# A change to a kernel

A Trainium2 kernel in Tile for eight cores. Each change is traced through the code before it is run; then its result is given, and at the end why.

## The inputs

From the reference program:

~~~python
kernel_name = 'mk_xattn_ffn_d1_seqx_r4_ca4cc9'
~~~

The reference program's inputs, by name, type and shape, before any split over the cores:

~~~text
x: bfloat16 [2, 512, 256]
ctx_1024: bfloat16 [2, 1024, 256]
L0_xattn_W_Q: bfloat16 [256, 256]
L0_xattn_b_Q: bfloat16 [256]
L0_xattn_W_K: bfloat16 [256, 256]
L0_xattn_b_K: bfloat16 [256]
L0_xattn_W_V: bfloat16 [256, 256]
L0_xattn_b_V: bfloat16 [256]
L0_xattn_W_O: bfloat16 [256, 256]
L0_xattn_b_O: bfloat16 [256]
L0_ffn_router_w: bfloat16 [8, 256]
L0_ffn_router_bias: bfloat16 [8]
L0_ffn_sw1: bfloat16 [256, 512]
L0_ffn_sw3: bfloat16 [256, 512]
L0_ffn_sw2: bfloat16 [512, 256]
L0_ffn_ew1: bfloat16 [8, 256, 256]
L0_ffn_ew2: bfloat16 [8, 256, 256]
~~~

## The kernel

This version passes the check below. Lines that stand in the diff are not repeated here, as marked.

~~~python
import numpy as np
from concourse import bass, mybir
from concourse.libnrt import PhysicalAddress, get_dma_mask_from_physical, logical_to_physical_core_id
BF = mybir.dt.bfloat16
FH = mybir.dt.float16
F32 = mybir.dt.float32
I32 = mybir.dt.int32
ACT = mybir.ActivationFunctionType
ALU = mybir.AluOpType
# ... lines 10 to 15 stand in the diff
D = 256
FK = 2 * D
FV = 2 * H * DV
GROUPS = [list(range(8))]
BOUND_SQ = (4.0 * 60.0) ** 2
def input_shard_spec():
    return {
        "x": ("core_a", ("core_b", "hbm"), None),
        "ctx_1024": ("core_a", ("core_b", "hbm"), None),
    }
def arm_phys(arm, r):
    base = arm.logical - arm.logical % 8
    phys = logical_to_physical_core_id(base + r, arm.node_id_4)
    return PhysicalAddress.from_phys(phys, node_id=arm.node_id_4)
def kernel(tc, ins, outs):
    nc = tc.nc
    out = outs[0]
    x = ins["x"][0]
    ctx = ins["ctx_1024"][0]
    W = {k: ins["L0_xattn_W_" + k] for k in "QKVO"}
    bias = {k: ins["L0_xattn_b_" + k] for k in "QKVO"}
    rw, rb = ins["L0_ffn_router_w"], ins["L0_ffn_router_bias"]
    sw1, sw3, sw2 = ins["L0_ffn_sw1"], ins["L0_ffn_sw3"], ins["L0_ffn_sw2"]
    ew1, ew2 = ins["L0_ffn_ew1"], ins["L0_ffn_ew2"]
    with (
        tc.sbuf_pool(name="sb", bufs=1) as sb,
        tc.sbuf_pool(name="wk", bufs=2) as wk,
        tc.psum_pool(name="pss", bufs=2) as pss,
        tc.psum_pool(name="psw", bufs=3) as psw,
        tc.psum_pool(name="psa", bufs=1) as psa,
    ):
        gath = [sb.tile([P, 3, D], BF, name="gath0"), sb.tile([P, 4, D], BF, name="gath1")]
        final = sb.tile([P, D], BF, name="final")
        ko = sb.tile([P, FK], BF, name="ko")
        vo = sb.tile([P, FV], BF, name="vo")
        kp = sb.tile([P, 3, FK], BF, name="kp")
        vp = sb.tile([P, 3, FV], BF, name="vp")
        body(tc, nc, sb, wk, pss, psw, psa, gath, final, ko, vo, kp, vp, x, ctx, W, bias,
             rw, rb, sw1, sw3, sw2, ew1, ew2)
        nc.sync.dma_start(out[0, 0:P, :], final[:])
        nc.scalar.dma_start(out[0, P:4 * P, :].rearrange("(r p) d -> p r d", p=P), gath[0][:])
        nc.sync.dma_start(out[1].rearrange("(r p) d -> p r d", p=P), gath[1][:])
def body(tc, nc, sb, wk, pss, psw, psa, gath, final, ko, vo, kp, vp, x, ctx, W, bias,
         rw, rb, sw1, sw3, sw2, ew1, ew2):
    order = tc.manual_schedule(engines={ET.PE, ET.Activation, ET.DVE, ET.Pool})
    with order:
        x_sb = sb.tile([P, D], BF, name="x_sb")
        ctxn = sb.tile([P, 2, D], BF, name="ctxn")
        wn = {k: sb.tile([P, 2, D], BF, name="wn" + k) for k in "QKVO"}
        def wload(eng, k):
# ... lines 66 to 72 stand in the diff
        wload(nc.scalar, "K")
        with nc.allow_non_contiguous_dma(reason="small bias columns"):
            nc.sync.dma_start(bk[:], bias["K"].rearrange("(c p) -> p c", p=P))
            nc.sync.dma_start(bq[:], bias["Q"].rearrange("(c p) -> p c", p=P))
        wload(nc.sync, "V")
        nc.scalar.preload_act_table_set("natural_log_exp_and_others")
        scr = sb.tile([P, P], BF, name="scr")
        nc.vector.memset(scr[:], 0.0)
        eps = sb.tile([P, 1], F32, name="eps")
        nc.vector.memset(eps[:], 1e-5)
        ident = sb.tile([P, P], BF, name="ident")
        nc.gpsimd.memset(ident[:], 1.0)
        nc.gpsimd.affine_select(ident[:], ident[:], pattern=[[1, P]], compare_op=ALU.is_equal,
                                fill=0.0, base=0, channel_multiplier=-1)
        hm = sb.tile([P, 8], BF, name="hm")
        nc.gpsimd.memset(hm[:], 1.0)
        nc.gpsimd.affine_select(hm[:], hm[:], pattern=[[-DK, 8]], compare_op=ALU.is_ge,
                                fill=0.0, base=0, channel_multiplier=1)
        nc.gpsimd.affine_select(hm[:], hm[:], pattern=[[DK, 8]], compare_op=ALU.is_ge,
                                fill=0.0, base=DK - 1, channel_multiplier=-1)
        hmf = sb.tile([P, 8, P], BF, name="hmf")
        nc.vector.tensor_copy(hmf[:], hm[:].unsqueeze(2).to_broadcast([P, 8, P]))
        idh = sb.tile([P, P], FH, name="idh")
        nc.gpsimd.tensor_copy(idh[:], ident[:])
        kvo_v = vo[:].rearrange("p (k h d) -> p k h d", k=2, h=H)
        nc.gpsimd.memset(kvo_v[:, :, :, DK:DV], 1.0)
# ... lines 99 to 106 stand in the diff
        rb_b = sb.tile([P, 8], BF, name="rb_b")
        nc.gpsimd.dma_start(rb_b[:], rb.rearrange("(o d) -> o d", o=1).to_broadcast([P, 8]))
        sw1_sb = sb.tile([P, 2, 512], BF, name="sw1_sb")
        sw3_sb = sb.tile([P, 2, 512], BF, name="sw3_sb")
        sw2_sb = sb.tile([P, 4, D], BF, name="sw2_sb")
        ew1_sb = sb.tile([P, 8, 2, D], BF, name="ew1_sb")
        ew2_sb = sb.tile([P, 8, 2, D], BF, name="ew2_sb")
        wload(nc.sync, "O")
        nc.sync.dma_start(sw1_sb[:], sw1.rearrange("(k p) h -> p k h", p=P))
        nc.sync.dma_start(sw3_sb[:], sw3.rearrange("(k p) h -> p k h", p=P))
        def transposes(dst, src, idt):
            nc.tensor.transpose(dst, src, idt)
        def dummy(n):
            ps = pss.tile([P, 4, P], F32, name="ps_d", tag="s")
            for _ in range(n):
                nc.tensor.matmul(ps[:], lhsT=scr[:], rhs=scr[:].unsqueeze(1).to_broadcast([P, 4, P]),
                                 start=True, stop=True)
        wT = {k: sb.tile([P, 2, D], BF, name="wT" + k) for k in "QKV"}
        def wtrans(k):
            ps = pss.tile([P, 2, D], BF, name="ps_wv", tag="s") if k == "V" else psw.tile([P, 2, D], BF, name="ps_wt", tag="w")
            for oc in range(2):
                for ic in range(2):
                    nc.tensor.transpose(ps[:, ic, oc * P:(oc + 1) * P], wn[k][:, oc, ic * P:(ic + 1) * P], ident[:])
            return ps
        dummy(6)
        st = sb.tile([P, 6], F32, name="st")
        mv = sb.tile([P, 2], F32, name="mv")
        rs = sb.tile([P, 1], F32, name="rs")
        nc.vector.bn_stats(st[:], x_sb[:])
        nc.vector.bn_aggr(mv[:], st[:])
        nc.scalar.activation(rs[:], mv[:, 1:2], ACT.Ln, bias=eps[:], scale=1.0)
        nc.scalar.activation(rs[:], rs[:], ACT.Exp, bias=0.0, scale=-0.5)
        nc.scalar.copy(wT["Q"][:], wtrans("Q")[:])
        xn = sb.tile([P, D], FH, name="xn")
        nc.vector.tensor_scalar(xn[:], x_sb[:], mv[:, 0:1], rs[:], op0=ALU.subtract, op1=ALU.mult)
        psc = psw.tile([P, 2, D], BF, name="ps_ct", tag="w")
        for ic in range(2):
            for j in range(2):
                nc.tensor.transpose(psc[:, ic, j * P:(j + 1) * P], ctxn[:, j, ic * P:(ic + 1) * P], ident[:])
        ctxT = sb.tile([P, 2, D], BF, name="ctxT")
        nc.vector.tensor_copy(ctxT[:], psc[:])
        psx = psw.tile([P, 2, P], FH, name="ps_xt", tag="w")
        for ic in range(2):
            nc.tensor.transpose(psx[:, ic, :], xn[:, ic * P:(ic + 1) * P], idh[:])
        xnT = sb.tile([P, 2, P], FH, name="xnT")
        nc.scalar.copy(xnT[:], psx[:])
        nc.vector.tensor_copy(wT["K"][:], wtrans("K")[:])
        def kproj(oc, k0, k1):
            ps = psw.tile([P, k1 - k0], F32, name="ps_k", tag="w")
            for ic in range(2):
                nc.tensor.matmul(ps[:], lhsT=wT["K"][:, ic, oc * P:(oc + 1) * P],
                                 rhs=ctxT[:, ic, k0:k1], start=ic == 0, stop=ic == 1)
            if oc == 0:
                nc.scalar.activation(ko[:, k0:k1], ps[:], ACT.Identity, bias=bk[:, 0:1], scale=1.0)
            else:
                nc.vector.tensor_scalar(ko[:, D:2 * D], ps[:], bk[:, 1:2], None, op0=ALU.add)
        qT = sb.tile([P, 2, P], BF, name="qT")
        psq = psw.tile([P, 2, P], F32, name="ps_q", tag="w")
        for oc in range(2):
            for ic in range(2):
                nc.tensor.matmul(psq[:, oc, :], lhsT=wT["Q"][:, ic, oc * P:(oc + 1) * P],
                                 rhs=xnT[:, ic, :], start=ic == 0, stop=ic == 1)
            nc.scalar.activation(qT[:, oc, :], psq[:, oc, :], ACT.Identity, bias=bq[:, oc:oc + 1], scale=1.0)
# ... lines 170 to 179 stand in the diff
        qblock(0, 1)
        nc.vector.tensor_copy(wT["V"][:], psv_t[:])
        qblock(1, 0)
        qblock(1, 1)
        def kslot(s):
# ... lines 185 to 211 stand in the diff
        for j in range(2):
# ... lines 213 to 219 stand in the diff
        xl = sb.tile([P, D], BF, name="xl")
        stb = sb.tile([P, 6], F32, name="stb")
        mvb = sb.tile([P, 2], F32, name="mvb")
        cmat = sb.tile([P, 2, D], BF, name="cmat")
        woc = sb.tile([P, 2, D], FH, name="woc")
        woT = sb.tile([P, 2, D], BF, name="woT")
        rwT = sb.tile([P, 2, 8], BF, name="rwT")
        rbt = sb.tile([P, 8], F32, name="rbt")
        iota8 = sb.tile([P, 8], F32, name="iota8")
        onesv = sb.tile([P, P], BF, name="onesv")
        ones1 = sb.tile([P, P], BF, name="ones1")
        def prep_pool():
            nc.gpsimd.memset(cmat[:], -1.0 / D)
            for c in range(2):
                nc.gpsimd.affine_select(cmat[:, c, :], cmat[:, c, :], pattern=[[1, D]], compare_op=ALU.not_equal,
                                        fill=1.0 - 1.0 / D, base=-c * P, channel_multiplier=-1)
            nc.gpsimd.memset(onesv[:], 1.0 / D)
            nc.gpsimd.memset(ones1[:], 1.0)
            nc.gpsimd.iota(iota8[:], pattern=[[1, 8]], base=0, channel_multiplier=0,
                           allow_small_or_imprecise_dtypes=True)
        prep_pool()
        for arm in tc.SwitchCoreId([ET.Pool], n=512):
            rank = arm.logical % 8
            grp = rank - rank % 4
            for i, (own, peer) in enumerate(((ko, kp), (vo, vp))):
                for d in range(1, 4):
                    dst = arm_phys(arm, grp + (rank + d) % 4)
                    mask = get_dma_mask_from_physical(arm.pa.phys, dst.phys)
                    cc.remote_dma(peer[:, d - 1, :], own[:], remote_sem=cc.sems[3 * i + d - 1],
                                  pid=dst.pnc, routing_id=dst.rid, dma_engine_mask=mask)
            for i, peer in enumerate((kp, vp)):
                for s in range(3):
                    src = arm_phys(arm, grp + (rank - s - 1) % 4)
                    m = get_dma_mask_from_physical(src.phys, arm.pa.phys)
                    cc.wait_inc(cc.sems[3 * i + s], bin(m).count("1"), acquire=[peer[:, s, :]])
        kv_cc.__exit__(None, None, None)
        for g in gath:
            nc.gpsimd.memset(g[:], 0.0)
        with tc.collective(replica_groups=GROUPS, shared_outs=[g[:] for g in gath], sems=2, stream="gather") as cc:
            nc.sync.dma_start(sw2_sb[:], sw2.rearrange("(k p) h -> p k h", p=P))
            nc.gpsimd.tensor_tensor(xb[:], x_sb[:], bo_b[:], op=ALU.add)
            for s in range(3):
                nc.gpsimd.tensor_copy(ew1_sb[0:1, 0, 0, s:s + 1], vp[0:1, s, 0:1])
            nc.gpsimd.tensor_copy(ew2_sb[0:1, 0, 0, 0:1], vp[0:1, 2, 0:1])
            for t, src in ((ew1_sb, ew1), (ew2_sb, ew2)):
                nc.sync.dma_start(t[:].rearrange("p e k h -> p (e k) h"), src.rearrange("e (k p) h -> p (e k) h", p=P))
            def prep_a():
                nc.vector.bn_stats(stb[:], xb[:])
                nc.vector.bn_aggr(mvb[:], stb[:])
                nc.gpsimd.tensor_scalar(xbc[:], xb[:], mvb[:, 0:1], None, op0=ALU.subtract)
# ... lines 270 to 280 stand in the diff
            def prep_c():
                ps = psw.tile([P, 2, 8], BF, name="ps_rw", tag="w")
                for c in range(2):
                    nc.tensor.transpose(ps[:, c, :], rwn[:, c * P:(c + 1) * P], ident[0:8, 0:8])
                nc.vector.tensor_scalar(rwT[:], ps[:], -1.0, None, op0=ALU.mult)
                nc.vector.scalar_tensor_tensor(rbt[:], iota8[:], -(2.0 ** -22), rb_b[:], op0=ALU.mult, op1=ALU.add)
            def prep_d(oc):
                if oc == 0:
# ... lines 289 to 295 stand in the diff
            kmx = sb.tile([P, 2, 5], F32, name="kmx")
            sqs = {}
            def norm_sq(s):
                w = P if s == 4 else D
                sq = wk.tile([P, 2, D], BF, name="sqn", bufs=2)
                sh = wk.tile([P, 2, P], BF, name="sqh", bufs=2)
                sqs[s] = so = wk.tile([P, 2, P // 2], BF, name="sqo", bufs=5)
                if s == 4:
                    nc.vector.tensor_copy(blk[:].rearrange("p (h i) -> p h i", h=8), hmf[:, :, 0:DK])
                    kk = qT[:]
                else:
                    kk = kslot(s).rearrange("p (a b) -> p a b", a=2)
                nc.vector.tensor_tensor(sq[:, :, 0:w], kk, kk, op=ALU.mult)
                if s == 4:
                    nc.vector.tensor_tensor(so[:], sq[:, :, 0:w // 2], sq[:, :, w // 2:w], op=ALU.max)
                else:
                    nc.vector.tensor_tensor(sh[:], sq[:, :, 0:w // 2], sq[:, :, w // 2:w], op=ALU.max)
                    nc.vector.tensor_tensor(so[:], sh[:, :, 0:w // 4], sh[:, :, w // 4:w // 2], op=ALU.max)
            def norm_max(s):
                ps = psw.tile([P, 2, P // 2], F32, name="ps_n", tag="w")
                nc.tensor.matmul(ps[:], lhsT=blk[:], rhs=sqs[s][:], start=True, stop=True)
                nc.vector.reduce_max(kmx[:, :, s], ps[:], axis=AX.X)
            okc = sb.tile([P, 2], BF, name="okc")
            oki = sb.tile([P, 1], I32, name="oki")
            km = sb.tile([P, 2], F32, name="km")
            nok = [None]
            def flag_a():
                nc.vector.reduce_max(km[:], kmx[:, :, 0:4], axis=AX.X)
                nc.vector.tensor_tensor(km[:], km[:], kmx[:, :, 4], op=ALU.mult)
                nc.vector.tensor_scalar(okc[:], km[:], BOUND_SQ, None, op0=ALU.is_le)
            def flag_b():
                ps = psw.tile([P, 1], F32, name="ps_f", tag="w")
                for c in range(2):
                    nc.tensor.matmul(ps[:], lhsT=ones1[:], rhs=okc[:, c:c + 1], start=c == 0, stop=c == 1)
                nc.vector.tensor_copy(oki[:], ps[:])
            def flag_c():
# ... lines 332 to 374 stand in the diff
                    attn_s = sb.tile([P, H, DK], FH, name="attn_s")
                    tiles = slow_tiles(sb, pss, psw)
# ... lines 377 to 458 stand in the diff
            for m in range(4):
                nc.tensor.matmul(psh[:], lhsT=hsh[:, m, :], rhs=sw2_sb[:, m, :], start=m == 0, stop=m == 3)
            fin = psa.tile([P, D], F32, name="fin", tag="a")
            acc = sb.tile([P, D], F32, name="acc")
            for g in range(4):
                hc = wk.tile([P, 2, 2, P], BF, name="hc", bufs=4)
                nc.vector.tensor_tensor(hc[:], hts[g][:],
                                        cbb[:, 2 * g:2 * g + 2, :].unsqueeze(2).to_broadcast([P, 2, 2, P]), op=ALU.mult)
                if g == 3:
                    nc.vector.scalar_tensor_tensor(acc[:], psh[:], rcol, x1[:], op0=ALU.mult, op1=ALU.add)
                for e in range(2):
                    for m in range(2):
                        nc.tensor.matmul(fin[:], lhsT=hc[:, e, m, :], rhs=ew2_sb[:, 2 * g + e, m, :],
                                         start=g == 0 and e == 0 and m == 0, stop=g == 3 and e == 1 and m == 1)
            nc.vector.scalar_tensor_tensor(final[:], fin[:], rec2[:], acc[:], op0=ALU.mult, op1=ALU.add)
            for arm in tc.SwitchCoreId([ET.Pool], n=512):
                rank, dst = arm.logical % 8, arm_phys(arm, 0)
                if rank:
                    g = rank // 4
                    mask = get_dma_mask_from_physical(arm.pa.phys, dst.phys)
                    cc.remote_dma(gath[g][:, rank - 4 if g else rank - 1, :], final[:], remote_sem=cc.sems[g],
                                  pid=dst.pnc, routing_id=dst.rid, dma_engine_mask=mask)
                else:
                    cc.wait_entry_barrier(synchronizes=[])
                    for g, ranks in enumerate((range(1, 4), range(4, 8))):
                        tot = 0
                        for r in ranks:
                            m = get_dma_mask_from_physical(arm_phys(arm, r).phys, dst.phys)
                            tot += bin(m).count("1")
                        cc.wait_inc(cc.sems[g], tot, acquire=[gath[g][:]])
def router(nc, sb, el, rbt, comb):
    s = sb.tile([P, 8], F32, name="r_s")
    sel = sb.tile([P, 8], F32, name="r_sel")
    m8 = sb.tile([P, 8], F32, name="r_m8")
    sm = sb.tile([P, 8], F32, name="r_sm")
    den = sb.tile([P, 1], F32, name="r_den")
    tiny = sb.tile([P, 1], F32, name="r_tiny")
    nc.vector.tensor_scalar(s[:], el[:], 1.0, None, op0=ALU.add)
    nc.vector.reciprocal(s[:], s[:])
    nc.vector.tensor_tensor(sel[:], s[:], rbt[:], op=ALU.add)
    nc.vector.max(m8[:], sel[:])
    nc.vector.scalar_tensor_tensor(sm[:], sel[:], m8[:, 1:2], s[:], op0=ALU.is_ge, op1=ALU.mult, accum_out=den[:])
    nc.vector.tensor_scalar(tiny[:], den[:], 1e-9, None, op0=ALU.is_le)
    nc.vector.tensor_scalar(s[:], s[:], tiny[:], None, op0=ALU.max)
    nc.vector.scalar_tensor_tensor(comb[:], sel[:], m8[:, 1:2], s[:], op0=ALU.is_ge, op1=ALU.mult)
    return den, tiny
def gate_factor(nc, sb, den, tiny):
    rec = sb.tile([P, 1], F32, name="r_rec")
    nc.vector.tensor_scalar(den[:], den[:], 1e-9, None, op0=ALU.add)
    nc.vector.scalar_tensor_tensor(rec[:], tiny[:], 2.0, den[:], op0=ALU.mult, op1=ALU.max)
    nc.vector.reciprocal(rec[:], rec[:])
    return rec
def slow_tiles(sb, pss, psw):
    return {
        "s": pss.tile([P, 4, D], F32, name="sl_s", tag="s"),
        "av": pss.tile([P, DV], F32, name="sl_av", tag="s"),
        "pT": psw.tile([P, 8, P], BF, name="sl_pTp", tag="w"),
# ... lines 516 to 521 stand in the diff
def slow_head(nc, t, qbd, kslot, vslot, ident, attn_s, oc, h):
    ps, pa, mx, rc, pe, pT = t["s"], t["av"], t["mx"], t["rc"], t["p"], t["pTs"]
    qh = qbd[:, oc, bass.ds(h, 1), :].rearrange("p a q -> p (a q)")
    for s in range(4):
        nc.tensor.matmul(ps[:, s, :], lhsT=qh, rhs=kslot(s)[:, oc * D:(oc + 1) * D], start=True, stop=True)
    nc.vector.reduce_max(mx[:], ps[:].rearrange("p s k -> p (s k)"), axis=AX.X)
    nc.vector.tensor_scalar(mx[:], mx[:], -0.25, None, op0=ALU.mult)
    nc.scalar.activation(pe[:].rearrange("p b k -> p (b k)"), ps[:].rearrange("p s k -> p (s k)"), ACT.Exp,
                         bias=mx[:], scale=0.25)
    for b in range(8):
        nc.tensor.transpose(t["pT"][:, b, :], pe[:, b, :], ident[:])
    nc.vector.tensor_copy(pT[:], t["pT"][:])
    for b in range(8):
        s, kb = divmod(b, 2)
        v = vslot(s)[:, kb, oc * 8:(oc + 1) * 8, :]
        nc.tensor.matmul(pa[:], lhsT=pT[:, b, :], rhs=v[:, bass.ds(h, 1), :].rearrange("p a d -> p (a d)"),
                         start=b == 0, stop=b == 7)
    nc.vector.reciprocal(rc[:], pa[:, DK:DV])
    nc.vector.tensor_scalar(attn_s[:, oc * 8:(oc + 1) * 8, :][:, bass.ds(h, 1), :].rearrange("p a d -> p (a d)"),
                            pa[:, 0:DK], rc[:], None, op0=ALU.mult)
~~~

## The check

Each version is built for the chip and then run in the instruction-level simulator with its race detector on. The run must end, and the outputs must be finite and agree with the reference within bounds. A version can fail by a data race, a semaphore race, a deadlock, NaN or inf, wrong values, a read of memory that it has not written, or a refusal by the build. The simulator fills memory that was never written with NaN and refuses most reads of bytes that still belong to an earlier tile. Tile gives a tile its slot at its first write; tiles of one tag take their slots in the order in which the code first writes them, while other ready work may be reordered; a deadlock over slots is found when the kernel is built. The race detector takes semaphore waits and drains, with what follows from them, as order. Queue order serves between TensorE's matmuls and transposes, except in the row-tile case below; on another engine it does not order a compute instruction's write after an earlier compute instruction's read, whatever the distance. It also counts as data races, when nothing orders them, two engines on one PSUM bank and 32-partition quadrant, reads included; two matmuls from different row tiles of one tiling mode into one bank and quadrant; and two Pool instructions in which different Q7 cores both read or both write the same 16 partitions, the cores being counted from each operand's start partition. A wait on an engine's compute instruction covers its earlier compute instructions. Most reads of SBUF or PSUM bytes last written under another tensor's name are refused, padding included.

## Change 1, to the kernel above

~~~diff
--- before.py
+++ after.py
@@ -10,6 +10,7 @@
 AX = mybir.AxisListType
 ET = mybir.EngineType
 P = 128
+Q2 = P // 2
 H = 16
 DK = 16
 DV = DK + 1
@@ -66,7 +67,6 @@
             eng.dma_start(wn[k][:], W[k].rearrange("(n p) d -> p n d", p=P))
         bq = sb.tile([P, 2], BF, name="bq")
         bk = sb.tile([P, 2], BF, name="bk")
-        bv = sb.tile([P, 2], BF, name="bv")
         nc.sync.dma_start(x_sb[:], x[:, :])
         wload(nc.scalar, "Q")
         nc.sync.dma_start(ctxn[:], ctx.rearrange("(n p) d -> p n d", p=P))
@@ -99,8 +99,8 @@
         kv_cc = tc.collective(replica_groups=GROUPS, shared_outs=[kp[:], vp[:]], sems=6)
         cc = kv_cc.__enter__()
         bo_b = sb.tile([P, D], BF, name="bo_b")
-        with nc.allow_non_contiguous_dma(reason="small bias columns"):
-            nc.gpsimd.dma_start(bv[:], bias["V"].rearrange("(c p) -> p c", p=P))
+        bv_b = sb.tile([P, D], BF, name="bv_b")
+        nc.gpsimd.dma_start(bv_b[:], bias["V"].rearrange("(o d) -> o d", o=1).to_broadcast([P, D]))
         nc.gpsimd.dma_start(bo_b[:], bias["O"].rearrange("(o d) -> o d", o=1).to_broadcast([P, D]))
         rwn = sb.tile([8, D], BF, name="rwn")
         nc.gpsimd.dma_start(rwn[:], rw[:, :])
@@ -170,10 +170,10 @@
             if oc == 0:
                 kproj(0, 0, P)
         qbd = sb.tile([P, 2, 8, P], BF, name="qbd")
-        def qblock(oc, hh):
-            hs = slice(hh * 4, hh * 4 + 4)
-            nc.vector.tensor_tensor(qbd[:, oc, hs, :], qT[:, oc:oc + 1, :].to_broadcast([P, 4, P]),
-                                    hmf[:, hs, :], op=ALU.mult)
+        def qblock(oc, a):
+            qs = slice(a * Q2, a * Q2 + Q2)
+            nc.vector.tensor_tensor(qbd[:, oc, :, qs], qT[:, oc:oc + 1, qs].to_broadcast([P, 8, Q2]),
+                                    hmf[:, :, qs], op=ALU.mult)
         kproj(0, P, D)
         psv_t = wtrans("V")
         qblock(0, 0)
@@ -185,27 +185,44 @@
             return ko[:] if s == 0 else kp[:, s - 1, :]
         def vslot(s):
             return (vo[:] if s == 0 else vp[:, s - 1, :]).rearrange("p (k h d) -> p k h d", k=2, h=H)
-        def scores(s, kb, oc, split=None):
-            big = pss.tile([P, 8, P], F32, name="ps_s", tag="s")
-            kt = kslot(s)[:, oc * D + kb * P:oc * D + (kb + 1) * P]
-            halves = [big[:, 0:4, :], big[:, 4:8, :]]
+        def tile_of(s, kb, c):
+            return [(c, 0), (c, 1)] if s == 0 else [(0, c), (1, c)]
+        def scores(s, kb, c, split=None):
+            big = pss.tile([P, 2, 8, Q2], F32, name="ps_s", tag="s")
+            halves = [big[:, 0], big[:, 1]]
             if split:
-                halves[0] = split[0].tile([P, 4, P], F32, name="ps_4", tag=split[1])[:]
-            for hh in range(2):
-                nc.tensor.matmul(halves[hh], lhsT=kt, rhs=qbd[:, oc, hh * 4:hh * 4 + 4, :], start=True, stop=True)
-            n = 4 if split else 8
-            pts = [wk.tile([P, n, P], BF, name=f"pt{n}", bufs=4) for _ in range(8 // n)]
-            for pt, src in zip(pts, halves if split else [big[:]]):
-                nc.scalar.activation(pt[:], src, ACT.Exp, bias=0.0, scale=0.25)
+                halves[0] = split[0].tile([P, 8, Q2], F32, name="ps_4", tag=split[1])[:]
+            def mm(i, rows, hs):
+                oc, a = tile_of(s, kb, c)[i]
+                kt = kslot(s)[:, oc * D + kb * P:oc * D + (kb + 1) * P]
+                nc.tensor.matmul(halves[i][:, hs, :], lhsT=kt[rows], rhs=qbd[rows, oc, hs, a * Q2:(a + 1) * Q2],
+                                 start=True, stop=True)
+            if split:
+                for i in range(2):
+                    mm(i, slice(0, P), slice(0, 8))
+            else:
+                for step in range(2):
+                    for i in range(2):
+                        hh = (step + i) % 2
+                        mm(i, slice(hh * 64, hh * 64 + 64), slice(hh * 4, hh * 4 + 4))
+            if split:
+                pts = [wk.tile([P, 8, Q2], BF, name="pt4", bufs=4)[:] for _ in range(2)]
+                for pt, src in zip(pts, halves):
+                    nc.scalar.activation(pt, src, ACT.Exp, bias=0.0, scale=0.25)
+            else:
+                pt = wk.tile([P, 2, 8, Q2], BF, name="pt8", bufs=4)
+                nc.scalar.activation(pt[:], big[:], ACT.Exp, bias=0.0, scale=0.25)
+                pts = [pt[:, 0], pt[:, 1]]
             return pts
-        def pv(s, kb, oc, pts):
+        def pv(s, kb, c, pts):
             vv = vslot(s)
-            n = 8 // len(pts)
-            for h in range(8):
-                nc.tensor.matmul(av[oc][:, h, :], lhsT=pts[h // n][:, h % n, :], rhs=vv[:, kb, oc * 8 + h, :],
-                                 start=s == 0 and kb == 0 and h == 0, stop=(s == 3 and kb == 1), skip_group_check=True)
+            for (oc, a), pt in zip(tile_of(s, kb, c), pts):
+                for j in range(4):
+                    h = oc * 8 + 2 * j
+                    nc.tensor.matmul(av[a][:, h // 2, :, :], lhsT=pt[:, 2 * j:2 * j + 2, :], rhs=vv[:, kb, h:h + 2, :],
+                                     start=s == 0 and kb == 0 and h == 0, stop=s == 3 and kb == 1, skip_group_check=True)
         pend = [(0, 0, 0, scores(0, 0, 0, (psa, "a")))]
-        av = [psw.tile([P, 8, DV], F32, name="av0", tag="w"), psa.tile([P, 8, DV], F32, name="av1", tag="a")]
+        av = [psw.tile([P, 8, 2, DV], F32, name="av0", tag="w"), psa.tile([P, 8, 2, DV], F32, name="av1", tag="a")]
         kproj(1, 0, D)
         pend.append((0, 1, 0, scores(0, 1, 0)))
         psv = psw.tile([P, 2, D], F32, name="ps_v", tag="w")
@@ -213,7 +230,8 @@
             for ic in range(2):
                 nc.tensor.matmul(psv[:, j, :], lhsT=ctxT[:, ic, j * P:(j + 1) * P],
                                  rhs=wT["V"][:, ic, :], start=ic == 0, stop=ic == 1)
-        nc.vector.tensor_copy(kvo_v[:, :, :, 0:DK], psv[:].rearrange("p j (h d) -> p j h d", h=H))
+        nc.vector.tensor_tensor(kvo_v[:, :, :, 0:DK], psv[:].rearrange("p j (h d) -> p j h d", h=H),
+                                bv_b[:].rearrange("p (o h d) -> p o h d", o=1, h=H).to_broadcast([P, 2, H, DK]), op=ALU.add)
         xb = sb.tile([P, D], F32, name="xb")
         xbc = sb.tile([P, D], F32, name="xbc")
         xh = sb.tile([P, D], BF, name="xh")
@@ -270,11 +288,16 @@
                 nc.gpsimd.tensor_copy(xh[:], xbc[:])
                 nc.gpsimd.tensor_tensor(xl[:], xbc[:], xh[:], op=ALU.subtract)
             pieces = {}
+            wo_p = sb.tile([P, 2, 2, P], BF, name="wo_p")
+            def prep_w():
+                for par in range(2):
+                    nc.vector.tensor_copy(wo_p[:, :, par, :].rearrange("p o (j i) -> p o j i", i=DK),
+                                          wn["O"][:].rearrange("p o (j a i) -> p o j a i", a=2, i=DK)[:, :, :, par, :])
             def prep_b(jc, oc):
                 if oc == 0:
                     pieces["wo"] = psw.tile([P, D], F32, name="ps_wo", tag="w")
                 ps = pieces["wo"]
-                nc.tensor.matmul(ps[:], lhsT=wn["O"][:, oc, jc * P:(jc + 1) * P], rhs=cmat[:, oc, :],
+                nc.tensor.matmul(ps[:], lhsT=wo_p[:, oc, jc, :], rhs=cmat[:, oc, :],
                                  start=oc == 0, stop=oc == 1)
                 if oc == 1:
                     nc.vector.tensor_copy(woc[:, jc, :], ps[:])
@@ -289,7 +312,7 @@
                     pieces["wt"] = psw.tile([P, 2, D], BF, name="ps_wt", tag="w")
                 ps = pieces["wt"]
                 for jc in range(2):
-                    nc.tensor.transpose(ps[:, jc, oc * P:(oc + 1) * P], wn["O"][:, oc, jc * P:(jc + 1) * P], ident[:])
+                    nc.tensor.transpose(ps[:, jc, oc * P:(oc + 1) * P], wo_p[:, oc, jc, :], ident[:])
                 if oc == 1:
                     nc.vector.tensor_copy(woT[:], ps[:])
             blk = sb.tile([P, P], BF, name="blk")
@@ -332,43 +355,78 @@
                 _, (v,) = nc.values_load_multi_w_load_instructions(
                     oki[0:1, 0:1], engines=[ET.PE, ET.Activation, ET.DVE, ET.Pool, ET.SP], min_val=0, max_val=2 * P)
                 nok[0] = v
-            rec = sb.tile([P, H], F32, name="rec")
-            attn = sb.tile([P, H, DK], FH, name="attn")
-            attnT = sb.tile([P, 2, P], FH, name="attnT")
-            def norm_a(c):
-                hs = slice(c * 8, c * 8 + 8)
-                nc.vector.reciprocal(rec[:, hs], av[c][:, :, DK])
-                nc.vector.tensor_tensor(attn[:, hs, :], av[c][:, :, 0:DK], rec[:, hs].unsqueeze(2).to_broadcast([P, 8, DK]),
-                                        op=ALU.mult)
-            def norm_b(c):
-                ps = psw.tile([P, P], FH, name="ps_at", tag="w")
-                nc.tensor.transpose(ps[:], attn[:].rearrange("p h d -> p (h d)")[:, c * P:(c + 1) * P], idh[:])
-                nc.vector.tensor_scalar(attnT[:, c, :], ps[:], bv[:, c:c + 1], None, op0=ALU.add)
+            rec = [sb.tile([P, 8], F32, name=f"rec{a}") for a in range(2)]
+            attn = [sb.tile([P, 8, DK], FH, name=f"attn{a}") for a in range(2)]
+            attnT = [sb.tile([P, 2, Q2], FH, name=f"attnT{a}") for a in range(2)]
+            def norm_a(a):
+                nc.vector.reciprocal(rec[a][:], av[a][:, :, 0, DK])
+                for par in range(2):
+                    r = slice(par * Q2, par * Q2 + Q2)
+                    nc.vector.tensor_tensor(attn[a][r], av[a][r, :, par, 0:DK],
+                                            rec[a][r].unsqueeze(2).to_broadcast([Q2, 8, DK]), op=ALU.mult)
+            def norm_b(a):
+                ps = psw.tile([P, 2, Q2], FH, name="ps_at", tag="w")
+                nc.tensor.transpose(ps[:].rearrange("p a q -> p (a q)"), attn[a][:].rearrange("p j d -> p (j d)"), idh[:])
+                nc.vector.tensor_copy(attnT[a][:], ps[:])
+            xcT = [sb.tile([P, 2, Q2], FH, name=f"xcT{a}") for a in range(2)]
+            sq2 = [sb.tile([P, 2, Q2], BF, name=f"sq2{a}") for a in range(2)]
+            xfT = [sb.tile([P, 2, Q2], FH, name=f"xfT{a}") for a in range(2)]
+            rstd0 = sb.tile([P, Q2], F32, name="rstd0")
+            def resid(a, xc=None):
+                if xc is None:
+                    xc = psw.tile([P, 2, Q2], F32, name="ps_xc", tag="w")[:]
+                for part in range(2):
+                    for dc in range(2):
+                        nc.tensor.matmul(xc[:, dc, :], lhsT=(xh, xl)[part][:, dc * P:(dc + 1) * P],
+                                         rhs=ident[:, a * Q2:(a + 1) * Q2],
+                                         start=part == 0 and dc == 0, stop=False, skip_group_check=True)
+                return xc
+            def oproj(a, xc):
+                for par in range(2):
+                    for dc in range(2):
+                        nc.tensor.matmul(xc[:, dc, :], lhsT=woc[:, par, dc * P:(dc + 1) * P], rhs=attnT[a][:, par, :],
+                                         start=False, stop=par == 1, skip_group_check=True)
+            def var_row(a, var):
+                for dc in range(2):
+                    nc.tensor.matmul(var, lhsT=onesv[:], rhs=sq2[a][:, dc, :], start=dc == 0, stop=dc == 1)
+            def first_a(xc=None):
+                pieces["xc0"] = resid(0, xc)
+            def first_b():
+                oproj(0, pieces["xc0"])
+                nc.vector.tensor_copy(xcT[0][:], pieces["xc0"])
+                nc.vector.tensor_tensor(sq2[0][:], xcT[0][:], xcT[0][:], op=ALU.mult)
+            def first_c(var=None):
+                if var is None:
+                    var = psw.tile([P, Q2], F32, name="ps_var0", tag="w")[:]
+                pieces["var0"] = var
+                var_row(0, var)
+            def first_d():
+                nc.scalar.activation(rstd0[:], pieces["var0"], ACT.Ln, bias=eps[:], scale=1.0)
+                nc.scalar.activation(rstd0[:], rstd0[:], ACT.Exp, bias=0.0, scale=-0.5)
+            def first_e():
+                nc.vector.tensor_tensor(xfT[0][:], xcT[0][:], rstd0[:].unsqueeze(1).to_broadcast([P, 2, Q2]), op=ALU.mult)
             seq = [(0, 0, 1), (0, 1, 1)]
             seq += [(s, kb, 0) for s in (1, 2, 3) for kb in range(2)]
             seq += [(s, kb, 1) for s in (1, 2, 3) for kb in range(2)]
-            extra = {0: [(norm_sq, 4)], 1: [(prep_b, 0, 0), (norm_sq, 0)], 2: [(prep_b, 0, 1)],
+            extra = {0: [(prep_w,), (norm_sq, 4)], 1: [(prep_b, 0, 0), (norm_sq, 0)], 2: [(prep_b, 0, 1)],
                      3: [(prep_b, 1, 0), (norm_sq, 1)], 4: [(prep_b, 1, 1), (norm_sq, 2)], 5: [(prep_d, 0), (norm_sq, 3)],
-                     6: [(prep_d, 1), (norm_max, 4)], 7: [(norm_max, 0), (prep_a,)], 8: [(norm_max, 1)],
-                     9: [(norm_max, 2), (prep_c,)], 10: [(norm_max, 3), (flag_a,)], 11: [(norm_a, 0)],
-                     12: [(norm_b, 0), (flag_b,)], 13: [(flag_c,)]}
-            for i, (s, kb, oc) in enumerate(seq):
-                pend.append((s, kb, oc, scores(s, kb, oc, (psw, "w") if i == len(seq) - 1 else None)))
+                     6: [(prep_d, 1)], 7: [(norm_max, 4), (prep_a,)], 8: [(norm_max, 0)], 9: [(norm_max, 1)],
+                     10: [(norm_a, 0), (norm_max, 2), (norm_max, 3)], 11: [(norm_b, 0), (flag_a,), (first_a,)],
+                     12: [(first_b,), (flag_b,)], 13: [(flag_c,), (first_c,), (prep_c,)]}
+            for i, (s, kb, c) in enumerate(seq):
+                pend.append((s, kb, c, scores(s, kb, c, (psw, "w") if i == len(seq) - 1 else None)))
                 for f, *args in extra.get(i, ()):
                     f(*args)
                 while len(pend) > (3 if i < 4 else 2):
                     pv(*pend.pop(0))
-            xc = psw.tile([P, 2, P], F32, name="ps_xc", tag="w")
-            for part in range(2):
-                for dc in range(2):
-                    ds = slice(dc * P, (dc + 1) * P)
-                    nc.tensor.matmul(xc[:, dc, :], lhsT=(xh, xl)[part][:, ds], rhs=ident[:],
-                                     start=part == 0 and dc == 0, stop=False, skip_group_check=True)
+            first_d()
+            xc = resid(1)
             while pend:
                 pv(*pend.pop(0))
             norm_a(1)
             dummy(2)
             norm_b(1)
+            first_e()
             dummy(1)
             if True:
                 with tc.If(nok[0] < 2 * P):
@@ -377,82 +435,95 @@
                     for oc in range(2):
                         with tc.For_i(0, 8) as h:
                             slow_head(nc, tiles, qbd, kslot, vslot, ident, attn_s, oc, h)
+                    for par in range(2):
+                        nc.vector.tensor_copy(tiles["perm"][:], attn_s[:].rearrange("p (j a) i -> p a j i", a=2)[:, par])
+                        nc.tensor.transpose(tiles["tr"][:, par, :], tiles["perm"][:].rearrange("p j i -> p (j i)"), idh[:])
+                        for a in range(2):
+                            nc.vector.tensor_copy(attnT[a][:, par, :], tiles["tr"][:, par, a * Q2:(a + 1) * Q2])
+                    first_a(tiles["s"][:, 0, 0:P].rearrange("p (c q) -> p c q", c=2))
+                    first_b()
+                    first_c(tiles["s"][:, 2, 0:Q2])
+                    first_d()
+                    first_e()
+            oproj(1, xc)
+            nc.scalar.activation(sq2[1][:], xc, ACT.Square)
+            nc.vector.tensor_copy(xcT[1][:], xc)
+            ps13 = pss.tile([P, 2, 4, P], F32, name="ps_13", tag="s")
+            ph0 = pss.tile([P, 2, 4, P], F32, name="ps_h0", tag="s")
+            def shared_up(pst, wsb, src, a):
+                for m in range(4):
                     for c in range(2):
-                        nc.tensor.transpose(tiles["tr"][:, c, :], attn_s[:].rearrange("p h d -> p (h d)")[:, c * P:(c + 1) * P], idh[:])
-                        nc.vector.tensor_scalar(attnT[:, c, :], tiles["tr"][:, c, :], bv[:, c:c + 1], None, op0=ALU.add)
-            for part in range(2):
+                        nc.tensor.matmul(pst[:, m, a * Q2:(a + 1) * Q2], lhsT=wsb[:, c, m * P:(m + 1) * P],
+                                         rhs=src[a][:, c, :], start=c == 0, stop=c == 1)
+            def up(e0, ph, a):
+                for e in range(2):
+                    for m in range(2):
+                        for c in range(2):
+                            nc.tensor.matmul(ph[:, 2 * e + m, a * Q2:(a + 1) * Q2],
+                                             lhsT=ew1_sb[:, e0 + e, c, m * P:(m + 1) * P],
+                                             rhs=xfT[a][:, c, :], start=c == 0, stop=c == 1)
+            shared_up(ps13[:, 1], sw3_sb, xcT, 0)
+            shared_up(ps13[:, 0], sw1_sb, xfT, 0)
+            var = psw.tile([P, Q2 + 1], F32, name="ps_var", tag="w")
+            var_row(1, var[:, 0:Q2])
+            for a in range(2):
                 for dc in range(2):
-                    nc.tensor.matmul(xc[:, dc, :], lhsT=woc[:, part, dc * P:(dc + 1) * P], rhs=attnT[:, part, :],
-                                     start=False, stop=part == 1, skip_group_check=True)
-            sq2 = sb.tile([P, 2, P], BF, name="sq2")
-            nc.scalar.activation(sq2[:], xc[:], ACT.Square)
-            xcT = sb.tile([P, 2, P], FH, name="xcT")
-            nc.vector.tensor_copy(xcT[:], xc[:])
-            pr = psa.tile([P, D], F32, name="ps_res", tag="a")
-            for c in range(2):
-                nc.tensor.matmul(pr[:], lhsT=attnT[:, c, :], rhs=woT[:, c, :], start=c == 0, stop=c == 1)
-            dummy(1)
-            var = psw.tile([P, P + 1], F32, name="ps_var", tag="w")
-            for dc in range(2):
-                nc.tensor.matmul(var[:, 0:P], lhsT=onesv[:], rhs=sq2[:, dc, :], start=dc == 0, stop=dc == 1)
-            for dc in range(2):
-                nc.tensor.matmul(var[:, P:P + 1], lhsT=sq2[:, dc, :], rhs=onesv[:, 0:1], start=dc == 0, stop=dc == 1)
-            psr = psw.tile([P, 8], F32, name="ps_r", tag="w")
-            for c in range(2):
-                nc.tensor.matmul(psr[:], lhsT=xcT[:, c, :], rhs=rwT[:, c, :], start=c == 0, stop=c == 1)
-            rstd = sb.tile([P, P + 1], F32, name="rstd")
+                    nc.tensor.matmul(var[a * Q2:(a + 1) * Q2, Q2:Q2 + 1], lhsT=sq2[a][:, dc, :], rhs=onesv[:, 0:1],
+                                     start=dc == 0, stop=dc == 1)
+            psr = psa.tile([P, 8], F32, name="ps_r", tag="a")
+            for a in range(2):
+                for c in range(2):
+                    nc.tensor.matmul(psr[a * Q2:(a + 1) * Q2, :], lhsT=xcT[a][:, c, :], rhs=rwT[:, c, :],
+                                     start=c == 0, stop=c == 1)
+            rstd = sb.tile([P, Q2 + 1], F32, name="rstd")
             nc.scalar.activation(rstd[:], var[:], ACT.Ln, bias=eps[:], scale=1.0)
             nc.scalar.activation(rstd[:], rstd[:], ACT.Exp, bias=0.0, scale=-0.5)
-            rcol = rstd[:, P:P + 1]
+            rcol = rstd[:, Q2:Q2 + 1]
             el = sb.tile([P, 8], F32, name="el")
             nc.scalar.activation(el[:], psr[:], ACT.Exp, bias=0.0, scale=rcol)
             nc.scalar.preload_act_table_set("gelu_and_others")
+            up(0, ph0[:, 0], 0)
+            up(2, ph0[:, 1], 0)
+            shared_up(ps13[:, 1], sw3_sb, xcT, 1)
+            nc.vector.tensor_tensor(xfT[1][:], xc, rstd[:, 0:Q2].unsqueeze(1).to_broadcast([P, 2, Q2]), op=ALU.mult)
             x1 = sb.tile([P, D], F32, name="x1")
-            nc.vector.tensor_tensor(x1[:], pr[:], xb[:], op=ALU.add)
-            xfT = sb.tile([P, 2, P], FH, name="xfT")
-            nc.vector.tensor_tensor(xfT[:], xc[:], rstd[:, 0:P].unsqueeze(1).to_broadcast([P, 2, P]), op=ALU.mult)
-            ps13 = pss.tile([P, 2, 4, P], F32, name="ps_13", tag="s")
-            ph0 = pss.tile([P, 2, 4, P], F32, name="ps_h0", tag="s")
-            def shared_up(pst, wsb, rhs):
-                for m in range(4):
-                    for c in range(2):
-                        nc.tensor.matmul(pst[:, m, :], lhsT=wsb[:, c, m * P:(m + 1) * P], rhs=rhs[:, c, :],
-                                         start=c == 0, stop=c == 1)
+            pr = psa.tile([P, D], F32, name="ps_res", tag="a")
+            for a in range(2):
+                for par in range(2):
+                    nc.tensor.matmul(pr[a * Q2:(a + 1) * Q2, :], lhsT=attnT[a][:, par, :], rhs=woT[:, par, :],
+                                     start=par == 0, stop=par == 1)
             hts = []
-            def up(e0, ph=None):
-                if ph is None:
-                    ph = psw.tile([P, 4, P], F32, name="ps_h", tag="w")[:]
-                for e in range(2):
-                    for m in range(2):
-                        for c in range(2):
-                            nc.tensor.matmul(ph[:, 2 * e + m, :], lhsT=ew1_sb[:, e0 + e, c, m * P:(m + 1) * P],
-                                             rhs=xfT[:, c, :], start=c == 0, stop=c == 1)
+            def gelu(ph):
                 ht = wk.tile([P, 2, 2, P], BF, name="ht", bufs=4)
                 nc.scalar.activation(ht[:].rearrange("p e m q -> p (e m) q"), ph, ACT.Gelu, bias=0.0, scale=1.0)
                 hts.append(ht)
             cbb = sb.tile([P, 8, P], BF, name="cbb")
             comb = sb.tile([P, 8], BF, name="comb")
             def combs(g):
-                pcb = ph0[:, 1 - g]
+                pcb = psw.tile([P, 4, P], F32, name="ps_cb", tag="w")[:]
                 for e in range(4):
                     nc.tensor.matmul(pcb[:, e, :], lhsT=comb[:, g * 4 + e:g * 4 + e + 1].to_broadcast([P, P]),
                                      rhs=ident[:], start=True, stop=True)
                 nc.scalar.copy(cbb[:, 4 * g:4 * g + 4, :], pcb)
-            shared_up(ps13[:, 1], sw3_sb, xcT)
-            nc.tensor.matmul(ph0[:, 0], lhsT=scr[:], rhs=scr[:].unsqueeze(1).to_broadcast([P, 4, P]),
-                             start=True, stop=True)
             den, tiny = router(nc, sb, el, rbt, comb)
-            shared_up(ps13[:, 0], sw1_sb, xfT)
+            nc.vector.tensor_tensor(x1[:], pr[:], xb[:], op=ALU.add)
+            shared_up(ps13[:, 0], sw1_sb, xfT, 1)
             ths = sb.tile([P, 4, P], F32, name="ths")
             nc.scalar.activation(ths[:], ps13[:, 0], ACT.Tanh, bias=0.0, scale=0.5)
-            up(0, ph0[:, 0])
+            up(0, ph0[:, 0], 1)
+            gelu(ph0[:, 0])
             nc.vector.scalar_tensor_tensor(ths[:], ths[:], 1.0, ps13[:, 0], op0=ALU.add, op1=ALU.mult)
             hsh = sb.tile([P, 4, P], BF, name="hsh")
             nc.vector.scalar_tensor_tensor(hsh[:], ths[:], 0.5, ps13[:, 1], op0=ALU.mult, op1=ALU.mult)
-            up(2)
-            combs(0)
-            up(4)
-            up(6)
+            up(2, ph0[:, 1], 1)
+            gelu(ph0[:, 1])
+            for e0 in (4, 6):
+                ph = psw.tile([P, 4, P], F32, name="ps_h", tag="w")[:]
+                up(e0, ph, 0)
+                up(e0, ph, 1)
+                if e0 == 4:
+                    combs(0)
+                gelu(ph)
             combs(1)
             rec2 = gate_factor(nc, sb, den, tiny)
             psh = pss.tile([P, D], F32, name="ps_sh", tag="s")
@@ -516,6 +587,7 @@
         "tr": psw.tile([P, 2, P], FH, name="sl_tr", tag="w"),
         "mx": sb.tile([P, 1], F32, name="sl_mx"),
         "rc": sb.tile([P, 1], F32, name="sl_rc"),
+        "perm": sb.tile([P, 8, DK], FH, name="sl_perm"),
         "p": sb.tile([P, 8, P], BF, name="sl_p"),
         "pTs": sb.tile([P, 8, P], BF, name="sl_pT"),
     }
~~~

### Trace

1. Hunks in order.
 - `Q2 = P // 2` is new and the `bv` tile is gone. `bv_b` [P, D] replaces it by a Pool DMA broadcast.
 - `qblock(oc, a)` now splits by query half instead of head half.
 - `scores` uses a `big` [P,2,8,Q2] tile of tag "s" and splits the contraction in two row ranges. `pts` and `pv` are reworked, and `av` becomes [P,8,2,DV].
 - The V evacuation adds `bv_b`.
 - `prep_w`/`wo_p` permute W_O, and `prep_b`/`prep_d` read `wo_p`.
 - `norm_a`/`norm_b`, `first_a` to `first_e`, `resid`, `oproj` and `var_row` work per query half. `extra` is rescheduled.
 - The slow path gains `sl_perm` and repeats the first half.
 - The tail is split by `a`: `ps13`, `ph0`, `var`, `psr` (psa), `pr` (psa) and `ps_h` (psw); `ps_cb` is now a psw tile.

2. `bv_b` and the V add. The DMA fills 128 x 256 bf16 under that name, and Tile orders the read. The PSUM input is [P,2,16,16] and the broadcast has the same shape. One PSUM input and one SBUF input on VectorE is legal, and the ones in `kvo_v[..., DK:DV]` stay untouched. Adding bv to V is equal to adding it after normalisation, since the weights sum to one. This closes.

3. `qblock`. The calls (0,0), (0,1), (1,0), (1,1) write `qbd[:, oc, :, 0:64]` and `[64:128]` for both oc, so all of `qbd` is written. `hmf` keeps head h nonzero only on partitions 16h to 16h+15. Heads 0:4 therefore need only partitions 0:64 and heads 4:8 only 64:128. Restricting the contraction is right in value.

4. `scores`, layout. `big` is 2 x 8 x 64 x 4 = 4096 bytes per partition, two banks. `halves[0]` is the 2048 bytes of the first bank and `halves[1]` the second. In the unsplit form the loop is `hh = (step + i) % 2` with `rows = slice(hh * 64, hh * 64 + 64)`. By hand:
 - m1: step 0, i 0, hh 0: rows 0:64, first bank, heads 0:4 (bytes 0 to 1023).
 - m2: step 0, i 1, hh 1: rows 64:128, second bank, heads 4:8.
 - m3: step 1, i 0, hh 1: rows 64:128, first bank, heads 4:8 (bytes 1024 to 2047).
 - m4: step 1, i 1, hh 0: rows 0:64, second bank, heads 0:4.

5. Does the row range change the tile position? The Trainium skill's TensorE page takes the row tile from where `lhsT` and `rhs` start in SBUF. Here both start at 0 or at 64 with K = 64, so these are two row tiles of one tiling mode. The output has 128 columns of stationary data, so every matmul writes all four quadrants.

6. Is m1 ordered against m3? They write one bank, all quadrants, from row tiles 0 and 64. The alternation makes the adjacent pair m1/m2 land in different banks, and m2/m3 share a row tile. That does not order m1 against m3: m3 follows m2 on its own row tile, and m1 is on the other. No semaphore stands between them, since both are TensorE instructions and get queue order only. The check says queue order does not serve across row tiles. The PSUM page says two row tiles may not access one bank at the same time and that software must synchronise them. m2 and m4 have the same relation in the second bank. The bytes are disjoint, but the rule is by bank and quadrant, so that does not save them.

7. Could something else supply the order? A wait by m3 on a semaphore that covers m1 would do it. m3 reads `kt`, `qbd` and writes `big`. Its inputs are already waited for by m1 and m2, and its slot was released before m1. No ACT or DVE instruction lies between m1 and m3; the Exp comes after m4. So nothing orders the pair. The first unsplit call is `scores(0, 1, 0)`, before the sequence loop, and all later ones but the last repeat the pattern. Both arms of `split` use full K and are free of it.

8. `pv`. `lhsT=pt[:, 2 * j:2 * j + 2, :]` has 128 columns and rhs 34 columns. Row half `par` with column block `par` is the useful part, which `norm_a` reads as `av[a][r, :, par, 0:DK]`. The denominator `av[a][:, :, 0, DK]` is read for all rows with par 0, though. For rows 64:128 (odd head) column DK of block 0 is lhsT's odd-head weights times the ones column of the even head. That column is 1, so the sum is the same denominator. This closes. The start flag falls on h = 0 at s = kb = 0 for both `av[0]` and `av[1]`; later columns find clear bits and overwrite.

9. `av[0]` complete at `norm_a(0)`, i = 10? Its last item is seq index 7. At the end of i = 9 the list holds two items (8, 9), so 7 has been popped. It is complete.

10. Slots. pss holds 2 x 2 banks, psw 3, psa 1, eight in all as tile sizes stay within them. At i = 13 `ps_4`, `ps_var0` and `ps_rw` fill psw; Exp, `first_d` and DVE free them before `xc` needs a slot, as ACT meets `first_d` without needing `xc`. In the slow branch `xc`, `sl_pTp` and `sl_tr` make three. In psa, `av1`, `ps_r`, `ps_res` and `fin` follow one another, each released by an earlier reader. No cycle appears.

11. The tail's `psr[a * Q2:...]`, `pr` and `var` column writes use M = 64 with K = 128. These are column tiles on separate quadrants of one row tile, which the PSUM page permits. In `var`, the column's `start` clears only bits after the row groups are finished, so data stays.

12. `norm_a` on rows 64:128 reads PSUM and `rec[a][r]` from the same start quadrant. `wo_p` is written for both `par` at i = 0, before `prep_b` at i = 1. The slow path's `tiles["s"][:, 2, 0:Q2]` starts at byte 2048, its own bank apart from `xc0`. These close.

13. Weighing. Steps 6 and 7 find an unordered pair of row-tile writes into one bank and quadrant, on every schedule and from the first unsplit `scores`. Nothing found would make the build refuse, and the arithmetic looks right. The forecast is that the race detector stops the run with a PSUM conflict between two matmuls of row tiles 0 and 64.

Verdict before the run: it fails with a data race (chance of passing: 8 in 100).

### Result

The version failed with a data race.

~~~text
concourse.bass_interp.WorkerRaceCondition: Worker process crashed during simulation: 1 (exit code 1), 2 (exit code 1), 3 (exit code 1), 4 (exit code 1), 5 (exit code 1), 6 (exit code 1), 7 (exit code 1), 8 (exit code 1)
Worker 1 raised bass_rust.PsumBankConflict: PSUM bank conflict (core 0): PE WRITE(ps_s_253) and the earlier PE WRITE(ps_s_253) both use PSUM bank 2, partitions 0-31, and nothing orders them: the earlier instruction is PE instruction #74 and engine PE is only synchronized with PE instructions through #64. PSUM collision: two Tensor Engine matmuls from different row tiles (stationary operands at SBUF partitions 0 and 64, tiling mode 64x128) write the same PSUM bank quadrant (partitions 0-127 and 0-127) without ordering. The PE array runs different row tiles of one tiling mode concurrently; on tr [cut]
Prior Instruction I-254 :  PE Matmult wait:S[DVE_88]>=11 out=[dt.float32@ps_s_253_set:[[1024, 128], [1, 256]]] in=[dt.bfloat16@qbd_224_set:[[2048, 64], [128, 4], [1, 64]], dt.bfloat16@ko_112_set+128:[[512, 64], [1, 128]]] start_tensor_calc=True stop_tensor_calc=True tile_size=(64, 128) tile_position=(0, 0) ldweights=False  layer=timed_kernel
Current Instruction I-256 :  PE Matmult out=[dt.float32@ps_s_253_set+256:[[1024, 128], [1, 256]]] in=[dt.bfloat16@qbd_224_set+131584:[[2048, 64], [128, 4], [1, 64]], dt.bfloat16@ko_112_set+32896:[[512, 64], [1, 128]]] start_tensor_calc=True stop_tensor_calc=True tile_size=(64, 128) tile_position=(64, 0) ldweights=False  layer=timed_kernel
Prior Instruction Traceback:
File "kernel.py", line 54, in kernel
body(tc, nc, sb, wk, pss, psw, psa, gath, final, ko, vo, kp, vp, x, ctx, W, bias,
File "kernel.py", line 227, in body
pend.append((0, 1, 0, scores(0, 1, 0)))
File "kernel.py", line 207, in scores
mm(i, slice(hh *
~~~

## Trying a fix

Steps 6 and 7 found it: I-254 is m1 and I-256 is m3 of `scores(0, 1, 0)`, both in PSUM bank 2, at row tiles 0 and 64. Each bank needs one row tile, so `hh`, not `i`, must select `big`'s bank.

~~~diff
--- before.py
+++ after.py
@@ -193,25 +193,26 @@
             if split:
                 halves[0] = split[0].tile([P, 8, Q2], F32, name="ps_4", tag=split[1])[:]
-            def mm(i, rows, hs):
+            def mm(i, dst, rows, hs):
                 oc, a = tile_of(s, kb, c)[i]
                 kt = kslot(s)[:, oc * D + kb * P:oc * D + (kb + 1) * P]
-                nc.tensor.matmul(halves[i][:, hs, :], lhsT=kt[rows], rhs=qbd[rows, oc, hs, a * Q2:(a + 1) * Q2],
+                nc.tensor.matmul(dst, lhsT=kt[rows], rhs=qbd[rows, oc, hs, a * Q2:(a + 1) * Q2],
                                  start=True, stop=True)
             if split:
                 for i in range(2):
-                    mm(i, slice(0, P), slice(0, 8))
+                    mm(i, halves[i], slice(0, P), slice(0, 8))
             else:
                 for step in range(2):
                     for i in range(2):
                         hh = (step + i) % 2
-                        mm(i, slice(hh * 64, hh * 64 + 64), slice(hh * 4, hh * 4 + 4))
+                        mm(i, big[:, hh, 4 * i:4 * i + 4, :], slice(hh * 64, hh * 64 + 64), slice(hh * 4, hh * 4 + 4))
             if split:
                 pts = [wk.tile([P, 8, Q2], BF, name="pt4", bufs=4)[:] for _ in range(2)]
                 for pt, src in zip(pts, halves):
                     nc.scalar.activation(pt, src, ACT.Exp, bias=0.0, scale=0.25)
+                pts = [[t[:, 2 * j:2 * j + 2, :] for j in range(4)] for t in pts]
             else:
                 pt = wk.tile([P, 2, 8, Q2], BF, name="pt8", bufs=4)
                 nc.scalar.activation(pt[:], big[:], ACT.Exp, bias=0.0, scale=0.25)
-                pts = [pt[:, 0], pt[:, 1]]
+                pts = [[pt[:, j // 2, 4 * i + 2 * (j % 2):4 * i + 2 * (j % 2) + 2, :] for j in range(4)] for i in range(2)]
             return pts
         def pv(s, kb, c, pts):
@@ -220,5 +221,5 @@
                 for j in range(4):
                     h = oc * 8 + 2 * j
-                    nc.tensor.matmul(av[a][:, h // 2, :, :], lhsT=pt[:, 2 * j:2 * j + 2, :], rhs=vv[:, kb, h:h + 2, :],
+                    nc.tensor.matmul(av[a][:, h // 2, :, :], lhsT=pt[j], rhs=vv[:, kb, h:h + 2, :],
                                      start=s == 0 and kb == 0 and h == 0, stop=s == 3 and kb == 1, skip_group_check=True)
         pend = [(0, 0, 0, scores(0, 0, 0, (psa, "a")))]
~~~

Rows 0:64 now write only the first bank of `big` and rows 64:128 only the second; a reused slot waits for the Exp. Tile sizes and slot counts stay. Pair j of half i sits at bank j // 2, block 4 * i + 2 * (j % 2), which `pv` now receives. The remaining risk is a fault later in the rewritten tail or slow branch that this early stop hid, since the run reached only the first unsplit scores. Chance of passing: 80 in 100.

The patched version passed the check.

The pass confirms that giving each bank of `big` one row tile removes the conflict; the patched version was not run on a chip. The patch cures the fault, adds no wait and keeps the row split and the query halves. What it gives up is the layout in which one half fills one bank, so `pv` takes a list of pair slices. No other printed matmul starts its contraction at row 64. The run does not show whether the slow branch was entered.

## Why change 1 failed

The deciding rule is on the Trainium skill's PSUM page: different row tiles may not access one bank at the same time, and software must order them. Before the change, `scores` used all 128 rows of `kt`, so there was one row tile and queue order was enough.

A chip may be harmed too: the page measured error 1004 at four or more fp32 columns per matmul, and these have 256, though here a matmul into the other bank stands between the two. That was not run for this kernel.

The trace in hindsight. The forecast was right by the right cause. Steps 4 to 7 decided it, and step 7 named the very call that failed.

In step 7, "Both arms of `split`" is loosely worded: only the calls with `split` set use full K, and the `else` arm is the faulty one.

Step 10 holds. By i = 13 `av0` has been released by `norm_a(0)` and `ps_xc` of `first_a` by `first_b`, so `ps_4`, `ps_var0` and `ps_rw` are the three tiles in psw before `xc`. The Exp, `first_d` and the `tensor_scalar` of `prep_c` release them, and none of these needs `xc`. The patched version leaves the lines of steps 9, 11 and 12 alone and changes only the `lhsT` indexing of step 8, so its pass supports these steps without testing each alone.

To carry over. When a matmul's contraction is split into row ranges, list the start partition and the PSUM bank of each matmul: two row tiles of one tiling mode must not write one bank and quadrant without a wait or an explicit drain that orders them, even on disjoint columns.
